# A change to a kernel

A Trainium2 kernel in Tile for eight cores. Each change is traced through the code before it is run; then its result is given, and at the end why.

## The inputs

From the reference program:

~~~python
kernel_name = 'mk_early_fusion_d1_tok_img768_r4_0cab35'
~~~

The reference program's inputs, by name, type and shape, before any split over the cores:

~~~text
x: bfloat16 [4, 3, 96, 96]
txt: bfloat16 [4, 512, 192]
L0_tok_W: bfloat16 [192, 768]
L0_tok_b: bfloat16 [192]
L0_tok_class_token: bfloat16 [1, 192]
L0_tok_pos_embedding: bfloat16 [37, 192]
L0_attn_w_qkv: bfloat16 [192, 576]
L0_attn_b_qkv: bfloat16 [576]
L0_attn_w_out: bfloat16 [192, 192]
L0_attn_b_out: bfloat16 [192]
L0_attn_w_mem: bfloat16 [192, 192]
L0_attn_b_mem: bfloat16 [192]
L0_attn_memory: bfloat16 [1, 64, 192]
L0_ffn_router_w: bfloat16 [8, 192]
L0_ffn_w1: bfloat16 [8, 192, 768]
L0_ffn_w2: bfloat16 [8, 768, 192]
~~~

## The kernel

This version passes the check below. Parts that the changes do not touch are left out, as marked.

~~~python
import numpy as np
import ml_dtypes
from concourse import bass, mybir
import concourse.tile as tile
BF = mybir.dt.bfloat16
F32 = mybir.dt.float32
AF = mybir.ActivationFunctionType
OP = mybir.AluOpType
AX = mybir.AxisListType
B = ("core_a", "core_b")
NQ = 275
NI = 19
MI = 83
EPS = 1e-5
QTS = ((0, 128), (128, 128), (256, NI))
KTS = (0, 1, 3, 4)
def input_shard_spec():
    return {"x": (B, None, None, None), "txt": (B, None, None)}
def kernel(tc, ins, outs):
    nc = tc.nc
    out = outs[0]
    groups = [list(range(8))]
    bf = ml_dtypes.bfloat16
    id_d = nc.inline_tensor(np.eye(128).astype(bf), name="id_tab")
    sel_np = np.zeros((128, 96), np.float32)
    for j in range(4):
        for t in range(NI):
            sel_np[32 * j + t, 64 + t] = 1.0
    sel_d = nc.inline_tensor(sel_np.astype(bf), name="sel_tab")
    with tc.sbuf_pool(name="sb", bufs=1) as sb, tc.psum_pool(name="ps", bufs=1) as ps, tc.manual_schedule():
        def psS(name="s"):
            return ps.tile([128, 2, 512], F32, name=name, tag="s", bufs=2)
        def psO(tag, name="o", dt=F32):
            return ps.tile([128, 512 if dt == F32 else 1024], dt, name=name, tag=tag, bufs=1)
        txt_sb = sb.tile([128, 768], BF, name="txt_sb")
        txt = ins["txt"]
        for h in range(2):
            nc.sync.dma_start(
                out=txt_sb[:, 384 * h : 384 * h + 384],
                in_=txt[0, 256 * h : 256 * h + 256, :].rearrange("(p j) c -> p (j c)", j=2),
            )
        wr = sb.tile([97, 2, 576], BF, name="wr")
        nc.scalar.dma_start(out=wr[0:96, :, :], in_=ins["L0_attn_w_qkv"].rearrange("(c p) n -> p c n", c=2))
        nc.scalar.dma_start(out=wr[96:97, 1, :], in_=ins["L0_attn_b_qkv"][:].unsqueeze(0))
        nc.scalar.preload_act_table_set("natural_log_exp_and_others")
        ident = sb.tile([128, 128], BF, name="ident")
        nc.sync.dma_start(out=ident[:], in_=id_d[:, :])
        Wt = sb.tile([96, 2, 768], BF, name="Wt")
        nc.sync.dma_start(out=Wt[:], in_=ins["L0_tok_W"].rearrange("(c p) n -> p c n", c=2))
        pat = sb.tile([36, 768], BF, name="pat")
        xi = ins["x"]
        for s_ in range(2):
            nc.sync.dma_start(
                out=pat[18 * s_ : 18 * s_ + 18, :].rearrange("n (a b) -> n a b", a=16),
                in_=xi[0, :, :, 48 * s_ : 48 * s_ + 48].rearrange("c (g a) b -> (c g) a b", a=16),
            )
        memn = sb.tile([96, 192], BF, name="memn")
        nc.sync.dma_start(out=memn[0:64, :], in_=ins["L0_attn_memory"][0, :, :])
        wmr = sb.tile([97, 2, 192], BF, name="wmr")
        nc.sync.dma_start(out=wmr[0:96, :, :], in_=ins["L0_attn_w_mem"].rearrange("(c p) n -> p c n", c=2))
        nc.sync.dma_start(out=wmr[96:97, 1, :], in_=ins["L0_attn_b_mem"][:].unsqueeze(0))
        posb = sb.tile([37, 192], BF, name="posb")
        nc.sync.dma_start(out=posb[:], in_=ins["L0_tok_pos_embedding"][:, :])
        tokb = sb.tile([37, 192], BF, name="tokb")
        nc.sync.dma_start(out=tokb[0:1, :], in_=ins["L0_tok_class_token"][:, :])
        nc.sync.dma_start(out=tokb[1:37, :], in_=ins["L0_tok_b"][:].unsqueeze(0).broadcast_to([36, 192]))
        wo = sb.tile([97, 2, 192], BF, name="wo")
        nc.sync.dma_start(out=wo[0:96, :, :], in_=ins["L0_attn_w_out"].rearrange("(c p) n -> p c n", c=2))
        nc.sync.dma_start(out=wo[96:97, 1, :], in_=ins["L0_attn_b_out"][:].unsqueeze(0))
        rwn = sb.tile([96, 192], BF, name="rwn")
        nc.gpsimd.memset(rwn[:], 0.0)
        nc.sync.dma_start(out=rwn[0:8, :], in_=ins["L0_ffn_router_w"][:, :])
        sel = sb.tile([128, 96], BF, name="sel")
        nc.sync.dma_start(out=sel[:], in_=sel_d[:, :])
        w1s = sb.tile([96, 8, 2, 768], BF, name="w1s")
        w2s = sb.tile([128, 8, 6, 192], BF, name="w2s")
        for e in range(0, 8, 2):
            for c in range(2):
                nc.sync.dma_start(
                    out=w1s[:, e : e + 2, c, :], in_=ins["L0_ffn_w1"][e : e + 2, 96 * c : 96 * c + 96, :].rearrange("e p f -> p e f")
                )
            nc.sync.dma_start(
                out=w2s[:, e : e + 2, :, :].rearrange("p e k c -> p e (k c)"),
                in_=ins["L0_ffn_w2"][e : e + 2].rearrange("e (p k) c -> p e (k c)", k=6),
# ... lines 85 to 161 stand in the diff
        def ln_stats(src, n, t, mvt):
            st = sb.tile([128, 6], F32, name="st", tag="st", bufs=3)
            nc.vector.bn_stats(st[0:n, :], src)
            nc.vector.bn_aggr(mvt[0:n, t, :], st[0:n, :])
        def ln_rstd(dst, mvt, n, t0, t1):
# ... lines 167 to 185 stand in the diff
            nc.tensor.matmul(o_, lhs(0, 96), rhs(0, 96), start=True, stop=False)
            nc.tensor.matmul(o_, lhs(1, 97), rhs(1, 97), start=False, stop=True)
        def wps(qk, g):
# ... lines 189 to 217 stand in the diff
                KT[32 * j : 32 * j + 32, g, 128 * kt : 128 * kt + 128],
# ... lines 219 to 239 stand in the diff
            for g in range(3):
                for i, kt in enumerate((0, 1, 3, 4, 2)):
                    for u in range(2):
# ... lines 243 to 261 stand in the diff
        hi = sb.tile([37, 192], F32, name="hi")
        def img_w(k, tag):
            pw = psO(tag, "pw", BF)
            for u in range(3):
                j = 3 * k + u
# ... lines 267 to 273 stand in the diff
                nc.tensor.transpose(pp[:, 36 * j : 36 * j + 36], patr[:, 128 * j : 128 * j + 128], ident[0:36, 0:36])
            nc.vector.tensor_copy(
                pT[:, :, 1:37].rearrange("p j (g s) -> p j s g", s=2),
                pp[:, 0:216].rearrange("p (j s g) -> p j s g", j=6, s=2),
            )
        def img_emb(tag):
            pt = psO(tag, "pt")
            for j in range(6):
                nc.tensor.matmul(pt[0:96, 0:192], pT[:, j, :], WT[:, j, :], start=(j == 0), stop=(j == 5))
            nc.vector.tensor_add(hi[:], pt[0:37, 0:192], hb[:])
            nc.gpsimd.tensor_copy(hib[0:37, :], hi[:])
            ln_stats(hi[:], 37, 4, mv)
        def img_ln():
            nc.vector.tensor_scalar(xni[0:37, :], hi[:], mv[0:37, 4, 0:1], rstd[0:37, 4:5], op0=OP.subtract, op1=OP.mult)
        def mem_T(tag):
            pm = psO(tag, "pm", BF)
            for c in range(2):
                nc.tensor.transpose(pm[0:96, 96 * c : 96 * c + 96], memn[:, 96 * c : 96 * c + 96], ident[0:96, 0:96])
            nc.vector.tensor_copy(mT[0:96, :, 64:128], pm[0:96, 0:192].rearrange("p (c m) -> p c m", c=2)[:, :, 0:64])
        def img_T(tag):
            pi = psO(tag, "pi", BF)
            for c in range(2):
                nc.tensor.transpose(pi[0:96, 96 * c : 96 * c + 96], xni[:, 96 * c : 96 * c + 96], ident[0:96, 0:96])
            nc.vector.tensor_copy(xT[0:96, :, 256:293], pi[0:96, 0:192].rearrange("p (c m) -> p c m", c=2)[:, :, 0:37])
        def mem_k(tag):
            k2 = psO(tag, "k2")
            for g in range(3):
                mm2c(
                    k2[:, 64 * g : 64 * g + 64],
                    lambda c, n: wm[0:n, c, 4 * g : 4 * g + 4, :].rearrange("p a b -> p (a b)"),
                    lambda c, n: mT[0:n, c, 64:128],
                )
            nc.vector.tensor_copy(KT[:, :, 320:384], k2[:, 0:192].rearrange("p (g m) -> p g m", g=3))
            for j in range(4):
                nc.gpsimd.tensor_copy(BD[32 * j : 32 * j + 32, :, j, :], KT[32 * j : 32 * j + 32, :, 320:384])
        def img_k(tag):
            k2 = psO(tag, "k2")
            for g in range(3):
                mm2c(k2[:, 64 * g : 64 * g + 37], wps(1, g), xts(256, 37))
                mm2c(k2[:, 64 * g + 40 : 64 * g + 40 + NI], wps(0, g), lambda c, n: xT[0:n, c, bass.ds(pe_h * 18 + 256, NI)])
            k2v = k2[:, 0:192].rearrange("p (g m) -> p g m", g=3)
            nc.vector.tensor_copy(KT[:, :, 256:293], k2v[:, :, 0:37])
            nc.vector.tensor_copy(QT[:, :, 256:NQ], k2v[:, :, 40 : 40 + NI])
        def k2_v(tag):
            pv = psO(tag, "pv2")
            mm2c(pv[:, 0:192], xts(256, 128), lambda c, n: wr[0:n, c, 384:576])
# ... lines 320 to 335 stand in the diff
            pM = psO(tag, "pM", BF)
            for g in range(3):
                nc.tensor.transpose(pM[:, 128 * g : 128 * g + m], Mp[0:m, qi, 4 * g : 4 * g + 4, :].rearrange("p a b -> p (a b)"), ident[0:m, 0:m])
            nc.vector.tensor_add(
                QA[:, :, q0 : q0 + qn], pM[:, 0:384].rearrange("p (g q) -> p g q", g=3)[:, :, r0 : r0 + qn], QT[:, :, q0 : q0 + qn]
            )
        rwT = sb.tile([96, 2, 8], BF, name="rwT")
        acc = sb.tile([128, 3, 192], F32, name="acc")
        mv2 = sb.tile([128, 3, 2], F32, name="mv2")
        rstd2 = sb.tile([128, 3], F32, name="rstd2")
        x2 = sb.tile([96, 2, NQ], BF, name="x2")
        def rw_prep(tag):
            pr = psO(tag, "pr", BF)
            for c in range(2):
                nc.tensor.transpose(pr[0:96, 96 * c : 96 * c + 96], rwn[:, 96 * c : 96 * c + 96], ident[0:96, 0:96])
            nc.vector.tensor_copy(rwT[:], pr[0:96, 0:192].rearrange("p (c m) -> p c m", c=2)[:, :, 0:8])
        def norm_tile(O, qi):
            q0, qn = QTS[qi]
            rec = sb.tile([128, 24], F32, name="rec", tag="rec", bufs=3)
            Ov = O[0:qn, 0:408].rearrange("p (h d) -> p h d", d=17)
            nc.vector.reciprocal(rec[0:qn, :], Ov[:, :, 16])
            on2 = sb.tile([128, 24, 16], F32, name="on2", tag="on2", bufs=2)
            nc.vector.tensor_mul(on2[0:qn], Ov[:, :, 0:16], rec[0:qn, :].unsqueeze(2).broadcast_to([qn, 24, 16]))
            on = onI if qi == 2 else sb.tile([128, 192], BF, name="on", tag="on", bufs=2)
            o4 = on2[0:qn].rearrange("p (h s) d -> p h s d", s=2)
            nc.vector.tensor_add(on[0:qn, :].rearrange("p (h d) -> p h d", h=12), o4[:, :, 0, :], o4[:, :, 1, :])
            return on
        def onT_tile(on, qi, tag):
            q0, qn = QTS[qi]
            m = 128 if qi < 2 else 96
            po = psO(tag, "po", BF)
            for c in range(2):
                nc.tensor.transpose(po[0:96, 128 * c : 128 * c + m], on[0:m, 96 * c : 96 * c + 96], ident[0:m, 0:m])
            nc.vector.tensor_copy(OnT[0:96, :, q0 : q0 + qn], po[0:96, 0:256].rearrange("p (c q) -> p c q", c=2)[:, :, 0:qn])
        def proj_tile(qi, tag):
            q0, qn = QTS[qi]
            lo, m, r0 = (q0, 128, 0) if qi < 2 else (NQ - MI, MI, 64)
            py = psO(tag, "py")
            nc.tensor.matmul(py[0:m, 0:192], OnT[0:96, 0, lo : lo + m], wo[0:96, 0, :], start=True, stop=False)
            nc.tensor.matmul(py[0:m, 0:192], OnT[0:97, 1, lo : lo + m], wo[0:97, 1, :], start=False, stop=(qi < 2))
            rs = slice(r0, r0 + qn)
            if qi == 2:
                nc.tensor.matmul(py[0:m, 0:192], selI[:, 0:MI], hib[:], start=False, stop=True)
                nc.vector.tensor_copy(acc[rs, qi, :], py[rs, 0:192])
            else:
                nc.vector.tensor_add(acc[:, qi, :], py[:, 0:192], txt_sb[:, bass.ds(dv_h * 384 + 192 * qi, 192)])
            st = sb.tile([128, 6], F32, name="st", tag="st", bufs=3)
            nc.vector.bn_stats(st[rs, :], acc[rs, qi, :])
            nc.vector.bn_aggr(mv2[rs, qi, :], st[rs, :])
        IR = slice(64, 64 + NI)
        def rows(qi):
            return slice(0, 128) if qi < 2 else IR
        def ln2_rstd(qi):
            rs = rows(qi)
            nc.scalar.activation(rstd2[rs, qi : qi + 1], mv2[rs, qi, 1:2], AF.Ln, bias=epsb[rs, :])
            nc.scalar.activation(rstd2[rs, qi : qi + 1], rstd2[rs, qi : qi + 1], AF.Exp, scale=-0.5)
        def ln2_apply(qi):
            rs = rows(qi)
            nc.vector.tensor_scalar(xn2[rs, qi, :], acc[rs, qi, :], mv2[rs, qi, 0:1], rstd2[rs, qi : qi + 1], op0=OP.subtract, op1=OP.mult)
        def x2_tile(qi, tag):
            q0, qn = QTS[qi]
            px = psO(tag, "px", BF)
            for c in range(2):
                nc.tensor.transpose(px[0:96, 128 * c : 128 * c + 128], xn2[:, qi, 96 * c : 96 * c + 96], ident[:])
            r0 = 0 if qi < 2 else 64
            nc.vector.tensor_copy(x2[:, :, q0 : q0 + qn], px[0:96, 0:256].rearrange("p (c q) -> p c q", c=2)[:, :, r0 : r0 + qn])
        rt = {}
        def router_mm(qi, tag):
            q0, qn = QTS[qi]
            rs = rows(qi)
            lo, m = (q0, 128) if qi < 2 else (NQ - MI, MI)
            pl = psO(tag, "pl")
            for c in range(2):
                nc.tensor.matmul(pl[0:m, 0:8], x2[:, c, lo : lo + m], rwT[:, c, :], start=(c == 0), stop=(c == 1))
            t8 = sb.tile([128, 8], F32, name="t8", tag="t8", bufs=3)
            nm = sb.tile([128, 1], F32, name="nm", tag="nm", bufs=3)
            lg = sb.tile([128, 8], F32, name="lg", tag="lg", bufs=3)
            nc.vector.tensor_copy(lg[rs, :], pl[rs, 0:8])
            nc.vector.max(t8[rs, :], lg[rs, :])
            nc.vector.tensor_scalar_mul(nm[rs, :], t8[rs, 0:1], -1.0)
            rt[qi] = (t8, nm, lg)
        def router_exp(qi):
            rs = rows(qi)
            t8, nm, lg = rt[qi]
            ex = sb.tile([128, 8], F32, name="ex", tag="ex", bufs=3)
            sm1 = sb.tile([128, 1], F32, name="sm1", tag="sm1", bufs=3)
            nc.scalar.activation(ex[rs, :], lg[rs, :], AF.Exp, bias=nm[rs, :], accum_out=sm1[rs, :])
            rt[qi] = (t8, lg, ex, sm1)
        def router_gate(qi):
            rs = rows(qi)
            t8, lg, ex, sm1 = rt[qi]
# ... lines 427 to 529 stand in the diff
        gb = sb.tile([128, 8, NI], F32, name="gb")
        hTs = {}
        def mm1_unit(e, m2):
            hT = hTs[e]
            s = psS("h1")
            for u in range(2):
                m = 2 * m2 + u
                for c in range(2):
                    w = w1s[:, e, c, :].rearrange("p (f k) -> p k f", k=6)[:, m, :]
                    nc.tensor.matmul(s[:, u, 0:NQ], w, x2[:, c, :], start=(c == 0), stop=(c == 1))
            nc.scalar.activation(hT[:, 2 * m2 : 2 * m2 + 2, :], s[:, :, 0:NQ], AF.Gelu_apprx_tanh)
        def gate_img(e):
            nc.vector.tensor_mul(
                hI[:, e, :, 0:NI], hTs[e][:, :, 256:NQ], gb[:, e, :].unsqueeze(1).broadcast_to([128, 6, NI])
            )
        def mm2(e):
            hT = hTs[e]
            y = psO(("oA", "oB")[e % 2], "y")
            for qi in range(2):
                for k in range(6):
                    nc.tensor.matmul(y[:, 192 * qi : 192 * qi + 192], hT[:, k, 128 * qi : 128 * qi + 128], w2s[:, e, k, :], start=(k == 0), stop=(k == 5))
            dst = res if e == 7 else acc
            for qi in range(2):
                nc.vector.scalar_tensor_tensor(dst[:, qi, :], y[:, 192 * qi : 192 * qi + 192], gate[:, qi, e : e + 1], acc[:, qi, :], op0=OP.mult, op1=OP.add)
        yI = psO("oI", "yI")
        def mm2_img(e0, e1):
            for e in range(e0, e1):
                for k in range(6):
                    n = 6 * e + k
                    j = n % 4
                    nc.tensor.matmul(
                        yI[32 * j : 32 * j + 32, 0:192], hI[:, e, k, :], w2s[:, e, k, :],
                        start=(n < 4), stop=(n >= 44), tile_position=(0, 32 * j),
                    )
        for e in range(8):
            hTs[e] = sb.tile([128, 6, NQ], BF, name="hT", tag="hT", bufs=3)
            for m2 in range(3):
                mm1_unit(e, m2)
            if e == 0:
                gp = psO("m", "gp")
                nc.tensor.matmul(gp[:, 0 : 8 * NI], onesI[:], gd[:].rearrange("p e t -> p (e t)"), start=True, stop=True)
                nc.vector.tensor_copy(gb[:].rearrange("p e t -> p (e t)"), gp[:, 0 : 8 * NI])
# ... lines 572 to 574 left out
            if e == 6:
                mm2_img(0, 6)
        mm2_img(6, 8)
        yIs = sb.tile([128, 192], BF, name="yIs")
        nc.vector.tensor_copy(yIs[:], yI[:, 0:192])
        mm2(7)
        yi = psO("m", "yi")
        nc.tensor.matmul(yi[0:96, 0:192], sel[:], yIs[:], start=True, stop=True)
        resI = sb.tile([128, 192], BF, name="resI")
        nc.vector.tensor_add(res[IR, 2, :], yi[IR, 0:192], acc[IR, 2, :])
        every = sb.tile([128, 8, 576], BF, name="every")
        with tc.collective(replica_groups=groups, shared_outs=[every[:]], sems=1) as cc:
            (recv,) = cc.sems
            inc = cc.remote_dma_broadcast_einops(every[:], res[:].rearrange("p a b -> p (a b)"), remote_sem=recv, repeat="R p f -> S p R f")
            cc.wait_inc(recv, inc, acquire=[every[:]])
        for b in range(4):
            eng = nc.sync if b % 2 == 0 else nc.scalar
            for h in range(2):
                r = 2 * b + h
                eng.dma_start(
                    out=out[b, 37 + 256 * h : 37 + 256 * h + 256, :].rearrange("(p j) c -> p j c", j=2),
                    in_=every[:, r, 0:384].rearrange("p (j c) -> p j c", j=2),
                )
                i0 = h
                nc.gpsimd.dma_start(
                    out=out[b, 18 * h + i0 : 18 * h + NI, :],
                    in_=every[64 + i0 : 64 + NI, r, 384:576],
                )
~~~

## The check

Each version is built for the chip and then run in the instruction-level simulator with its race detector on. The run must end, and the outputs must be finite and agree with the reference within bounds. A version can fail by a data race, a semaphore race, a deadlock, NaN or inf, wrong values, a read of memory that it has not written, or a refusal by the build. The simulator fills memory that was never written with NaN and refuses most reads of bytes that still belong to an earlier tile. Tile gives a tile its slot at its first write; tiles of one tag take their slots in the order in which the code first writes them, while other ready work may be reordered; a deadlock over slots is found when the kernel is built.

## Change 1, to the kernel above

~~~diff
--- before.py
+++ after.py
@@ -85,77 +85,82 @@
             )
         pe_h = nc.tensor.snap(nc.tensor.partition_id() % 2)
         dv_h = nc.vector.snap(nc.vector.partition_id() % 2)
+        def zero(eng, ap):
+            eng.memset(ap.bitcast(F32), 0.0)
+        zt = sb.tile([128, 512], BF, name="zt")
+        zero(nc.vector, zt[:])
         epsb = sb.tile([128, 1], F32, name="epsb")
         nc.vector.memset(epsb[:], EPS)
+        zero(nc.vector, wr[96:97, 0, :])
+        QBD = sb.tile([128, 3, 4, 256], BF, name="QBD")
+        for g in range(3):
+            zero(nc.vector, QBD[:, g].rearrange("p j q -> p (j q)"))
         wp = sb.tile([97, 2, 2, 12, 32], BF, name="wp")
-        nc.gpsimd.memset(wr[96:97, 0, :], 0.0)
-        nc.gpsimd.memset(wp[:, :, 0], 0.0)
-        nc.gpsimd.memset(wp[:, :, 1], 0.0)
+        zero(nc.gpsimd, wp[:].rearrange("p a b h d -> p (a b h d)"))
         nc.gpsimd.memset(wp[96:97, 1, 1, :, 17:18], 1.0)
         xT = sb.tile([97, 2, 640], BF, name="xT")
-        nc.gpsimd.memset(xT[96:97, :, :], 1.0)
-        for qk, eng in ((0, nc.gpsimd), (1, nc.gpsimd)):
-            src = wr[:, :, 192 * qk : 192 * qk + 192].rearrange("p c (h d) -> p c h d", h=12)
-            if qk == 0:
-                eng.tensor_scalar_mul(wp[:, :, 0, :, 0:16], src, 0.25)
-            else:
-                nc.gpsimd.tensor_copy(wp[:, :, 1, :, 0:16], src)
+        nc.gpsimd.memset(xT[96:97, 1, :], 1.0)
         KT = sb.tile([128, 3, 640], BF, name="KT")
-        V = sb.tile([128, 4, 12, 17], BF, name="V")
-        nc.gpsimd.memset(V[:, :, :, 16:17], 1.0)
-        nc.gpsimd.memset(KT[:, :, 293:320], 0.0)
-        nc.gpsimd.memset(xT[0:96, :, 293:384], 0.0)
+        patr = sb.tile([36, 768], BF, name="patr")
         pT = sb.tile([128, 6, 96], BF, name="pT")
         nc.gpsimd.memset(pT[:, :, 0:1], 0.0)
         nc.gpsimd.memset(pT[:, :, 37:96], 0.0)
-        patr = sb.tile([36, 768], BF, name="patr")
+        nc.gpsimd.memset(KT[:, :, 293:320], 0.0)
+        nc.gpsimd.memset(xT[0:96, :, 293:384], 0.0)
+        V = sb.tile([128, 4, 12, 17], BF, name="V")
+        nc.gpsimd.memset(V[:, :, :, 16:17], 1.0)
+        zero(nc.gpsimd, memn[64:96, :])
+        mT = sb.tile([97, 2, 128], BF, name="mT")
+        nc.gpsimd.memset(mT[:, :, 0:64], 0.0)
+        nc.gpsimd.memset(mT[96:97, 1, 64:128], 1.0)
         nc.gpsimd.tensor_copy(
             patr[:].rearrange("n (i a b) -> n i a b", i=3, a=16),
             pat[:].rearrange("n (a i b) -> n i a b", a=16, i=3),
         )
-        memp = memn
-        nc.gpsimd.memset(memn[64:96, :], 0.0)
-        mT = sb.tile([97, 2, 128], BF, name="mT")
-        nc.gpsimd.memset(mT[:, :, 0:64], 0.0)
-        nc.gpsimd.memset(mT[96:97, :, 64:128], 1.0)
         wm = sb.tile([97, 2, 12, 32], BF, name="wm")
-        nc.gpsimd.memset(wm[:], 0.0)
+        zero(nc.gpsimd, wm[:].rearrange("p a h d -> p (a h d)"))
         nc.gpsimd.memset(wm[96:97, 1, :, 16:17], 1.0)
-        nc.gpsimd.memset(wmr[96:97, 0, :], 0.0)
+        zero(nc.gpsimd, wmr[96:97, 0, :])
         nc.gpsimd.tensor_copy(wm[:, :, :, 0:16], wmr[:].rearrange("p c (h d) -> p c h d", h=12))
         hb = sb.tile([37, 192], F32, name="hb")
         nc.gpsimd.tensor_add(hb[:], posb[:], tokb[:])
         BD = sb.tile([128, 3, 4, 64], BF, name="BD")
-        nc.gpsimd.memset(BD[:], 0.0)
+        zero(nc.gpsimd, BD[:].rearrange("p g j m -> p (g j m)"))
         xni = sb.tile([96, 192], BF, name="xni")
-        nc.gpsimd.memset(xni[:], 0.0)
+        zero(nc.gpsimd, xni[:])
         hib = sb.tile([96, 192], BF, name="hib")
-        nc.gpsimd.memset(hib[:], 0.0)
+        zero(nc.gpsimd, hib[:])
         Mp = sb.tile([128, 3, 12, 32], BF, name="Mp")
-        nc.gpsimd.memset(Mp[:], 0.0)
+        zero(nc.gpsimd, Mp[:].rearrange("p q h d -> p (q h d)"))
         Vk2 = sb.tile([128, 12, 34], BF, name="Vk2")
-        nc.gpsimd.memset(Vk2[:], 0.0)
+        zero(nc.gpsimd, Vk2[:].rearrange("p h d -> p (h d)"))
         nc.gpsimd.memset(Vk2[0:37, :, 16:17], 1.0)
         nc.gpsimd.memset(Vk2[64:128, :, 33:34], 1.0)
         OnT = sb.tile([97, 2, NQ], BF, name="OnT")
-        nc.gpsimd.memset(OnT[96:97, :, :], 1.0)
         selI = sb.tile([96, 96], BF, name="selI")
-        nc.gpsimd.memset(selI[:], 0.0)
-        PI = sb.tile([128, 60 * NI + 64], BF, name="PI")
-        nc.gpsimd.memset(PI[:, 60 * NI :], 0.0)
+        PI = sb.tile([128, 60 * NI + 112], BF, name="PI")
         hI = sb.tile([128, 8, 6, 32], BF, name="hI")
-        nc.gpsimd.memset(hI[:], 0.0)
         onesI = sb.tile([96, 128], BF, name="onesI")
-        nc.gpsimd.memset(onesI[:], 1.0)
         gd = sb.tile([96, 8, NI], BF, name="gd")
-        nc.gpsimd.memset(gd[:], 0.0)
         gate = sb.tile([128, 3, 8], F32, name="gate")
         xn2 = sb.tile([128, 3, 192], BF, name="xn2")
-        nc.gpsimd.memset(xn2[:, 2, :], 0.0)
         res = sb.tile([128, 3, 192], BF, name="res")
-        nc.gpsimd.memset(res[:, 2, :], 0.0)
         onI = sb.tile([96, 192], BF, name="onI")
-        nc.gpsimd.memset(onI[:], 0.0)
+        def late_consts():
+            nc.gpsimd.memset(OnT[96:97, 1, :], 1.0)
+            zero(nc.gpsimd, selI[:])
+            zero(nc.gpsimd, PI[:, 60 * NI :])
+            zero(nc.gpsimd, onI[:])
+            zero(nc.gpsimd, xn2[:, 2, :])
+            nc.gpsimd.memset(gd[:], 0.0)
+            nc.gpsimd.memset(onesI[:], 1.0)
+            zero(nc.gpsimd, res[:, 2, :])
+            zero(nc.gpsimd, hI[:].rearrange("p e k t -> p (e k t)"))
+        def dummies(n, cols=512):
+            d = psS("dum")
+            for i in range(n):
+                nc.tensor.matmul(d[:, i % 2, 0:cols], zt[:, 0:128], zt[:, 0:cols], start=True, stop=True)
+        dummies(20)
         mv = sb.tile([128, 5, 2], F32, name="mv")
         rstd = sb.tile([128, 5], F32, name="rstd")
         xn = sb.tile([128, 4, 192], BF, name="xn")
@@ -167,19 +172,30 @@
             nc.scalar.activation(dst[0:n, t0:t1], mvt[0:n, t0:t1, 1], AF.Ln, bias=epsb[0:n, :])
             nc.scalar.activation(dst[0:n, t0:t1], dst[0:n, t0:t1], AF.Exp, scale=-0.5)
         for h in range(2):
+            sts = []
             for t in (2 * h, 2 * h + 1):
-                ln_stats(txt_sb[:, 192 * t : 192 * t + 192], 128, t, mv)
+                st = sb.tile([128, 6], F32, name="st", tag="st", bufs=4)
+                nc.vector.bn_stats(st[:], txt_sb[:, 192 * t : 192 * t + 192])
+                sts.append(st)
+            for t in (2 * h, 2 * h + 1):
+                nc.vector.bn_aggr(mv[:, t, :], sts[t % 2][:])
             ln_rstd(rstd, mv, 128, 2 * h, 2 * h + 2)
+        nc.vector.tensor_copy(
+            wp[:, :, :, :, 0:16].rearrange("p c s h d -> p c (s h) d"), wr[:, :, 0:384].rearrange("p c (h d) -> p c h d", d=16)
+        )
         for h in range(2):
             for t in (2 * h, 2 * h + 1):
                 nc.vector.tensor_scalar(xn[:, t, :], txt_sb[:, 192 * t : 192 * t + 192], mv[:, t, 0:1], rstd[:, t : t + 1], op0=OP.subtract, op1=OP.mult)
         for h in range(2):
-            pa = psO(("oA", "oI")[h], "pa", BF)
+            pa = psO(("oA", "oB")[h], "pa", BF)
             for u in range(2):
                 for c in range(2):
                     nc.tensor.transpose(pa[0:96, 256 * c + 128 * u : 256 * c + 128 * u + 128], xn[:, 2 * h + u, 96 * c : 96 * c + 96], ident[:])
-            nc.vector.tensor_copy(xT[0:96, 0, 384 * h : 384 * h + 256], pa[0:96, 0:256])
-            nc.scalar.copy(xT[0:96, 1, 384 * h : 384 * h + 256], pa[0:96, 256:512])
+            dst = xT[0:96, :, 384 * h : 384 * h + 256]
+            if h == 0:
+                nc.scalar.copy(dst, pa[0:96, 0:512].rearrange("p (c q) -> p c q", c=2))
+            else:
+                nc.vector.tensor_copy(dst, pa[0:96, 0:512].rearrange("p (c q) -> p c q", c=2))
         QT = sb.tile([128, 3, NQ], BF, name="QT")
         QA = sb.tile([128, 3, NQ], BF, name="QA")
         def mm2c(o_, lhs, rhs):
@@ -189,29 +205,27 @@
             return lambda c, n: wp[0:n, c, qk, 4 * g : 4 * g + 4, :].rearrange("p a b -> p (a b)")
         def xts(a, n_):
             return lambda c, n: xT[0:n, c, a : a + n_]
-        def qk_text(g):
-            kq = psS("kq")
-            mm2c(kq[:, 0, 0:256], wps(0, g), lambda c, n: xT[0:n, c, bass.ds(pe_h * 384, 256)])
+        def qk_text(g, tq, tk):
+            pq = psO(tq, "pq")
+            pk = psO(tk, "pk")
             for hh in range(2):
-                mm2c(kq[:, 1, 256 * hh : 256 * hh + 256], wps(1, g), xts(384 * hh, 256))
-            nc.scalar.copy(QT[:, g, 0:256], kq[:, 0, 0:256])
-            if g == 0:
-                nc.vector.tensor_copy(KT[:, g, 0:256], kq[:, 1, 0:256])
-                nc.vector.tensor_copy(KT[:, g, 384:640], kq[:, 1, 256:512])
-            else:
-                nc.vector.tensor_copy(
-                    KT[:, g, :].rearrange("p (a b) -> p a b", b=128).rearrange("p a b -> p a b")[:, 0:2, :], kq[:, 1, 0:256].rearrange("p (a b) -> p a b", b=128)
-                )
-                nc.vector.tensor_copy(KT[:, g, 384:640], kq[:, 1, 256:512])
+                mm2c(pk[:, 256 * hh : 256 * hh + 256], wps(1, g), xts(384 * hh, 256))
+                if hh == 0:
+                    mm2c(pq[:, 0:256], wps(0, g), lambda c, n: xT[0:n, c, bass.ds(pe_h * 384, 256)])
+            nc.scalar.copy(QT[:, g, 0:256], pq[:, 0:256])
+            nc.vector.tensor_copy(KT[:, g, 0:256], pk[:, 0:256])
+            nc.vector.tensor_copy(KT[:, g, 384:640], pk[:, 256:512])
+            for j in range(4):
+                nc.vector.tensor_copy(QBD[32 * j : 32 * j + 32, g, j, :], QT[32 * j : 32 * j + 32, g, 0:256])
         def v_text(i, tag):
             pv = psO(tag, "pv")
             for u in range(2):
                 kt = KTS[i + u]
                 mm2c(pv[:, 192 * u : 192 * u + 192], xts(128 * kt, 128), lambda c, n: wr[0:n, c, 384:576])
             nc.vector.tensor_copy(V[:, i : i + 2, :, 0:16], pv[:, 0:384].rearrange("p (u h d) -> p u h d", u=2, h=12))
-        PA = sb.tile([128, 12, 5, 128], BF, name="PA")
-        PB = sb.tile([128, 12, 5, 128], BF, name="PB")
-        PIv = PI[:, 0 : 60 * NI].rearrange("p (h k q) -> p h k q", h=12, k=5)
+        PA = sb.tile([128, 3, 5, 4, 128], BF, name="PA")
+        PB = sb.tile([128, 3, 5, 4, 128], BF, name="PB")
+        PIv = PI[:, 0 : 60 * NI].rearrange("p (x j q) -> p j x q", x=15, j=4)
         def s_block(dst, kt, g, j, q0, qn, qsrc):
             nc.tensor.matmul(
                 dst,
@@ -219,21 +233,22 @@
                 qsrc[32 * j : 32 * j + 32, g, q0 : q0 + qn],
                 start=True, stop=True, tile_position=(32 * j, 0),
             )
-        def unit(P, q0, g, jj, qsrc):
+        def unit(P, q0, g, part):
             s = psS("su")
-            for i, kt in enumerate(KTS):
-                for u in range(2):
-                    s_block(s[:, u, 128 * i : 128 * i + 128], kt, g, 2 * jj + u, q0, 128, qsrc)
-            h = 4 * g + 2 * jj
-            nc.scalar.activation(P[:, h : h + 2, 0:4, :].rearrange("p h k q -> p h (k q)"), s[:], AF.Exp)
+            for i in range(2):
+                kt = KTS[2 * part + i]
+                nc.tensor.matmul(s[:, i, :], KT[:, g, 128 * kt : 128 * kt + 128], QBD[:, g, :, q0 : q0 + 128], start=True, stop=True)
+            nc.scalar.activation(
+                P[:, g, 2 * part : 2 * part + 2].rearrange("p k j q -> p k (j q)"), s[:], AF.Exp, scale=0.25
+            )
         def unit2(P, q0, jj):
             s = psS("su2")
             for g in range(3):
                 for u in range(2):
                     s_block(s[:, u, 128 * g : 128 * g + 128], 2, g, 2 * jj + u, q0, 128, QA)
             nc.scalar.activation(
-                P[:, :, 4, :].rearrange("p (g j) q -> p j g q", g=3)[:, 2 * jj : 2 * jj + 2, :, :],
-                s[:, :, 0:384].rearrange("p u (g q) -> p u g q", g=3), AF.Exp,
+                P[:, :, 4].rearrange("p g j q -> p j g q")[:, 2 * jj : 2 * jj + 2],
+                s[:, :, 0:384].rearrange("p u (g q) -> p u g q", g=3), AF.Exp, scale=0.25,
             )
         def unitI(jj, qsrc):
             s = psS("suI")
@@ -243,19 +258,20 @@
                         o_ = NI * (5 * g + i)
                         s_block(s[:, u, o_ : o_ + NI], kt, g, 2 * jj + u, 256, NI, QA if kt == 2 else qsrc)
             nc.scalar.activation(
-                PIv.rearrange("p (g j) k q -> p j g (k q)", g=3)[:, 2 * jj : 2 * jj + 2],
-                s[:, :, 0 : 15 * NI].rearrange("p u (g x) -> p u g x", g=3), AF.Exp,
+                PIv[:, 2 * jj : 2 * jj + 2],
+                s[:, :, 0 : 15 * NI].rearrange("p u (x q) -> p u x q", x=15), AF.Exp, scale=0.25,
             )
         def pv_block(O, P, h, idx):
             rhs = V[:, idx, h, :] if idx < 4 else Vk2[:, h, :]
             n = 17 if idx < 4 else 34
+            g, j = h // 4, h % 4
             if P is PI:
-                a = NI * (5 * h + idx)
-                lhs, m = PI[:, a : a + MI], MI
+                a = NI * ((5 * g + idx) * 4 + j)
+                lhs = PI[:, a : a + 128]
             else:
-                lhs, m = P[:, h, idx, :], 128
+                lhs = P[:, g, idx, j, :]
             nc.tensor.matmul(
-                O[0:m, 34 * h : 34 * h + n], lhs, rhs,
+                O[:, 34 * h : 34 * h + n], lhs, rhs,
                 start=(h == 0 and idx == 0), stop=(idx == 4), skip_group_check=True,
             )
         WT = sb.tile([128, 6, 192], BF, name="WT")
@@ -267,7 +283,7 @@
                 for c in range(2):
                     o_ = 192 * u + 96 * c
                     nc.tensor.transpose(pw[:, o_ : o_ + 96], Wt[:, c, 128 * j : 128 * j + 128], ident[0:96, 0:96])
-            nc.vector.tensor_copy(WT[:, 3 * k : 3 * k + 3, :], pw[:, 0:576].rearrange("p (u c) -> p u c", u=3))
+            nc.scalar.copy(WT[:, 3 * k : 3 * k + 3, :], pw[:, 0:576].rearrange("p (u c) -> p u c", u=3))
         def img_p(tag):
             pp = psO(tag, "pp", BF)
             for j in range(6):
@@ -320,16 +336,17 @@
             mm2c(pv[:, 192:384], lambda c, n: mT[0:n, c, :], lambda c, n: wmr[0:n, c, :])
             nc.vector.tensor_copy(Vk2[0:37, :, 0:16], pv[0:37, 0:192].rearrange("p (h d) -> p h d", h=12))
             nc.vector.tensor_copy(Vk2[64:128, :, 17:33], pv[64:128, 192:384].rearrange("p (h d) -> p h d", h=12))
-        def mem_max(qi):
+        def mem_max(qi, tags):
             q0, qn = QTS[qi]
             lo, m, r0 = (q0, 128, 0) if qi < 2 else (NQ - 96, 96, 96 - NI)
-            sm = psS("sm")
-            smf = sm[:].rearrange("p a b -> p (a b)")
-            for g in range(3):
-                nc.tensor.matmul(smf[0:m, 256 * g : 256 * g + 256], QT[:, g, lo : lo + m], BD[:, g, :, :].rearrange("p a b -> p (a b)"), start=True, stop=True)
-            nc.vector.tensor_reduce(
-                Mp[0:m, qi, :, 16], smf[0:m, 0:768].rearrange("p (h m) -> p h m", h=12), axis=AX.X, op=OP.max, negate=True
-            )
+            for half in range(2):
+                sm = psO(tags[half], "sm")
+                for g, j0, j1 in (((0, 0, 4), (1, 0, 2)), ((1, 2, 4), (2, 0, 4)))[half]:
+                    o_ = 64 * (4 * g + j0 - 6 * half)
+                    nc.tensor.matmul(sm[0:m, o_ : o_ + 64 * (j1 - j0)], QT[:, g, lo : lo + m], BD[:, g, j0:j1, :].rearrange("p a b -> p (a b)"), start=True, stop=True)
+                nc.vector.tensor_reduce(
+                    Mp[0:m, qi, 6 * half : 6 * half + 6, 16], sm[0:m, 0:384].rearrange("p (h m) -> p h m", h=6), axis=AX.X, op=OP.max, negate=True
+                )
         def mem_shift(qi, tag):
             q0, qn = QTS[qi]
             m, r0 = (128, 0) if qi < 2 else (96, 96 - NI)
@@ -427,103 +444,94 @@
             nc.vector.reciprocal(sm1[rs, :], sm1[rs, :])
             nc.vector.tensor_scalar(lg[rs, :], lg[rs, :], t8[rs, 1:2], sm1[rs, :], op0=OP.is_ge, op1=OP.mult)
             nc.vector.tensor_mul(gate[rs, qi, :], lg[rs, :], ex[rs, :])
-        qk_text(0)
-        unit(PA, 0, 0, 0, QT)
-        unit(PA, 0, 0, 1, QT)
-        qk_text(1)
-        unit(PA, 0, 1, 0, QT)
-        v_text(0, "oB")
+        def pvs(O, P, hs, idxs):
+            for h in hs:
+                for i in idxs:
+                    pv_block(O, P, h, i)
+        R4 = range(4)
+        img_w(0, "oI")
+        qk_text(0, "m", "oA")
+        img_w(1, "oB")
+        unit(PA, 0, 0, 0)
+        unit(PA, 0, 0, 1)
+        qk_text(1, "oI", "m")
+        unit(PA, 0, 1, 0)
+        qk_text(2, "oA", "oB")
+        unit(PA, 0, 1, 1)
+        v_text(0, "oI")
         v_text(2, "m")
-        unit(PA, 0, 1, 1, QT)
-        qk_text(2)
+        late_consts()
+        unit(PA, 0, 2, 0)
+        img_p("oB")
+        mem_T("oI")
         O_A = psO("oA", "O_A")
-        def pv2h(O, P, h, idxs):
-            for hh in (h, h + 1):
-                for i in idxs:
-                    pv_block(O, P, hh, i)
-        R4 = range(4)
-        pv2h(O_A, PA, 0, R4)
-        mem_T("oI")
-        mem_k("m")
-        unit(PA, 0, 2, 0, QT)
-        pv2h(O_A, PA, 2, R4)
-        img_w(0, "oB")
-        img_w(1, "oI")
-        unit(PA, 0, 2, 1, QT)
-        pv2h(O_A, PA, 4, R4)
-        img_p("m")
-        mem_max(0)
-        img_emb("oI")
-        unit(PB, 128, 0, 0, QT)
-        pv2h(O_A, PA, 6, R4)
+        pvs(O_A, PA, range(0, 4), R4)
+        unit(PA, 0, 2, 1)
+        img_emb("m")
+        mem_k("oB")
+        pvs(O_A, PA, range(4, 8), R4)
+        unit(PB, 128, 0, 0)
         ln_rstd(rstd, mv, 37, 4, 5)
         img_ln()
+        mem_max(0, ("oI", "m"))
+        unit(PB, 128, 0, 1)
+        img_T("oB")
+        pvs(O_A, PA, range(8, 12), R4)
+        unit(PB, 128, 1, 0)
+        img_k("oI")
         mem_shift(0, "m")
-        unit(PB, 128, 0, 1, QT)
-        pv2h(O_A, PA, 8, R4)
-        img_T("oI")
-        img_k("m")
-        mem_max(1)
-        nc.vector.tensor_copy(selI[0:37, 0:NI] if False else selI[0:37, 64 : 64 + NI], ident[0:37, bass.ds(dv_h * 18, NI)])
-        unit(PB, 128, 1, 0, QT)
-        pv2h(O_A, PA, 10, R4)
-        k2_v("oI")
+        k2_v("oB")
+        unit(PB, 128, 1, 1)
+        nc.vector.tensor_copy(selI[0:37, 64 : 64 + NI], ident[0:37, bass.ds(dv_h * 18, NI)])
+        mem_max(1, ("oI", "m"))
+        unit2(PA, 0, 0)
+        mem_max(2, ("oI", "m"))
+        unit2(PA, 0, 1)
         O_B = psO("oB", "O_B")
-        mem_shift(1, "m")
-        pv2h(O_B, PB, 0, R4)
-        unit2(PA, 0, 0)
-        mem_max(2)
-        unit2(PA, 0, 1)
+        pvs(O_B, PB, range(0, 4), R4)
+        mem_shift(1, "oI")
+        unit(PB, 128, 2, 0)
         mem_shift(2, "m")
-        pv2h(O_B, PB, 2, R4)
-        unit(PB, 128, 1, 1, QT)
-        for h in range(12):
-            pv_block(O_A, PA, h, 4)
+        pvs(O_A, PA, range(12), (4,))
         onA = norm_tile(O_A, 0)
-        unit(PB, 128, 2, 0, QT)
-        pv2h(O_B, PB, 4, R4)
+        unit(PB, 128, 2, 1)
+        rw_prep("oI")
         onT_tile(onA, 0, "m")
-        rw_prep("oI")
-        unit(PB, 128, 2, 1, QT)
-        proj_tile(0, "m")
-        pv2h(O_B, PB, 6, R4)
+        pvs(O_B, PB, range(4, 8), R4)
+        unitI(0, QT)
+        proj_tile(0, "oA")
+        unitI(1, QT)
+        pvs(O_B, PB, range(8, 12), R4)
         ln2_rstd(0)
         ln2_apply(0)
-        unitI(0, QT)
-        pv2h(O_B, PB, 8, R4)
-        x2_tile(0, "oA")
-        unitI(1, QT)
+        unit2(PB, 128, 0)
         O_I = psO("oI", "O_I")
-        router_mm(0, "m")
-        pv2h(O_B, PB, 10, R4)
-        unit2(PB, 128, 0)
-        for h in range(0, 12):
-            for i in range(5):
-                pv_block(O_I, PI, h, i)
+        pvs(O_I, PI, range(12), range(5))
+        unit2(PB, 128, 1)
         onIv = norm_tile(O_I, 2)
-        unit2(PB, 128, 1)
+        x2_tile(0, "m")
+        router_mm(0, "oA")
         router_exp(0)
-        router_gate(0)
+        pvs(O_B, PB, range(12), (4,))
         onT_tile(onIv, 2, "m")
-        for h in range(12):
-            pv_block(O_B, PB, h, 4)
         onB = norm_tile(O_B, 1)
-        onT_tile(onB, 1, "oI")
-        proj_tile(1, "m")
-        ln2_rstd(1)
         proj_tile(2, "oA")
         ln2_rstd(2)
+        onT_tile(onB, 1, "oI")
+        ln2_apply(2)
+        x2_tile(2, "m")
+        proj_tile(1, "oB")
+        ln2_rstd(1)
+        router_gate(0)
+        router_mm(2, "oA")
         ln2_apply(1)
-        ln2_apply(2)
-        x2_tile(1, "oB")
-        x2_tile(2, "oI")
+        router_exp(2)
+        x2_tile(1, "oI")
         router_mm(1, "m")
-        router_mm(2, "oA")
         router_exp(1)
-        router_exp(2)
         nc.scalar.preload_act_table(AF.Gelu_apprx_tanh)
+        router_gate(2)
         router_gate(1)
-        router_gate(2)
         nc.vector.tensor_mul(
             gd[IR], gate[IR, 2, :].unsqueeze(2).broadcast_to([NI, 8, NI]), ident[IR, IR].unsqueeze(1).broadcast_to([NI, 8, NI])
         )
~~~

### Trace

Step 1. The diff, hunk by hunk.
- Lines 85-161: adds `zero` (memset through a float32 view), `zt`, `QBD`, `late_consts` and `dummies(20)` on tag "s". It writes the ones rows of xT, mT and OnT for chunk 1 only, drops the 0.25 on q, and grows PI from +64 to +112 columns.
- Lines 167-189: statistics through `st` with bufs=4; one vector copy fills wp; `pa` uses oA/oB.
- Lines 189-219: `qk_text` takes two tags, fills QBD; PA/PB become [128, 3, 5, 4, 128]; PIv is reordered.
- Lines 219-267: `unit` uses QBD, Exp takes scale=0.25, `pv_block` uses the new indices and 128 columns for PI.
- Lines 267-336: the WT copy moves to ScalarE; `mem_max` is split into halves over two tags.
- Lines 427-529: the whole issue order is rewritten.

Step 2. Are the float32 views whole words? Free sizes are 512 (zt), 576 (wr row), 1024 (QBD[g]), 1536 (wp), 768 (wm, BD), 192 (memn, wmr row, xni, hib, onI, xn2[:, 2, :], res[:, 2, :]), 1152 (Mp), 408 (Vk2), 96 (selI), 1536 (hI). All are even. `PI[:, 60 * NI :]` starts at element 1140, byte 2280, a multiple of 4, and holds 112 elements. The Trainium skill asks only for a start at a multiple of the element size, so these are legal.

Step 3. Do the narrowed ones rows leave something unwritten? `mm2c` reads `lhs(0, 96)` and `lhs(1, 97)`, so row 96 of chunk 0 is never read in xT or mT. `proj_tile` reads `OnT[0:96, 0, ...]` and `OnT[0:97, 1, ...]`. Row 96 is closed. The copy into wp reads `wr[:, :, 0:384]` over 97 rows and both chunks; row 96 of chunk 0 is written by `zero(nc.vector, wr[96:97, 0, :])`, the rest by the two DMAs.

Step 4. Does dropping 0.25 change the result? Every Exp in `unit`, `unit2` and `unitI` now has `scale=0.25`. The maximum in Mp comes from unscaled q, and QA = q plus that shift, so exp(0.25·(s − max)) equals the old value. Consistent.

Step 5. `unit` with QBD. For j=0..3, `QBD[32j:32j+32, g, j, :]` receives QT; the rest is zero from the vector memsets, so one matmul yields four heads side by side. part=0 covers KTS 0,1 and part=1 covers 3,4; P[:, g, idx, j] in `pv_block` uses the same indices. Output is 512 fp32, one bank. The rhs is [128, 4, 128] against a flat 512 output: equal counts; whether the builder compares the dimensions is not printed.

Step 6. PI. Writer: x = 5g+i, at column (x·4 + j)·19. Reader: a = 19·((5g+idx)·4+j). First trip a=0; a middle trip h=5, idx=2 gives (7·4+1)·19=551; last is h=11, idx=4: (14·4+3)·19=1121, and 1121+128=1249, inside 1252. Columns past 1140 are zeroed in `late_consts`. The 112 columns close this.

Step 7. `mem_max` halves. half 0: g=0 at 0..256, g=1 j0..2 at 256..384. half 1: g=1 j2..4 at 64·(6−6)=0, g=2 at 128..384. Mp heads 0..5 and 6..11 follow. For qi=2, lo=179 reads QT 179..274, whose image part `img_k` wrote earlier.

Step 8. Slots. Tag "s": 2 slots of 2 banks plus oA, oB, oI, m makes 8 banks. O_A takes oA after pq of `qk_text(2, "oA", "oB")` and keeps it until `norm_tile(O_A, 0)`; between them only oB, oI and m are taken. O_B takes oB after `k2_v("oB")` and keeps it until `norm_tile(O_B, 1)`; meanwhile oA, oI and m serve. O_I holds oI until `norm_tile(O_I, 2)`, with m and oA used after. No tag is asked for while its holder waits on later work, so no cycle appears. Tag "st" is asked for with bufs=4 and bufs=3; the pages' silence on mixed counts settles nothing, and the Trainium skill does not say.

Step 9. Exp inputs and PV order. Heads 0..3 of PA follow both units of g=0; 4..7 follow `unit(PA, 0, 1, 1)`; 8..11 follow `unit(PA, 0, 2, 1)`. `unit2(PA, 0, 0)` follows `mem_shift(0, "m")`, `img_k` and `mem_k`. `unitI` follows `mem_shift(2, "m")`. The first matmul into each O has start set and clears that bank's bits; later disjoint columns overwrite, as the PSUM page describes.

Step 10. The tail was reordered: who writes the operands of tile 2? The new lines are, in order,
`onT_tile(onIv, 2, "m")`, `onB = norm_tile(O_B, 1)`, `proj_tile(2, "oA")`, `ln2_rstd(2)`, `onT_tile(onB, 1, "oI")`.
In `proj_tile`, qi=2 gives lo = 275−83 = 192 and m = 83, so the matmul reads `OnT[0:96, 0, 192:275]` and `OnT[0:97, 1, 192:275]`. Writers of OnT rows 0:96: `onT_tile(onA, 0)` writes columns 0..127, `onT_tile(onIv, 2)` writes 256..274, and `onT_tile(onB, 1)` writes 128..255. The last is issued after the read. `late_consts` writes only `OnT[96:97, 1, :]`. Hence columns 192..255 of rows 0:96 are unwritten at the read.

Step 11. Could a schedule save it? `onT_tile(onB, 1)` follows in code; its transposes are on TensorE behind the projection matmuls, whose written order `tc.manual_schedule()` keeps. The vector copy that fills 128..255 needs those transposes, so it always comes later. The old order had `onT_tile(onB, 1, "oI")` before `proj_tile(2, "oA")`; the change lost that.

Step 12. Does the garbage matter, given only rows 64..82 of py are used? Stationary columns 0..63 produce output rows 0..63, which `acc[rs, ...]` skips, so the final numbers would not take the NaN. The read itself is still of never-written bytes, which the check names as a failure.

Step 13. The same pattern again: `router_mm(2, "oA")` has lo=192 and reads `x2[:, c, 192:275]`, while `x2_tile(1, "oI")`, writer of 128..255, comes after it. A second read of unwritten columns 192..255.

Step 14. Weighing. Steps 2 to 9 found nothing certain; mixed bufs on "st" stays open. Steps 10 and 11 are certain on every schedule and met first, at the projection matmul of tile 2; step 13 would follow. The forecast is a read of never-written OnT columns; a report as NaN on the way is the nearest alternative.

Verdict before the run: it reads memory that it has not written, or goes out of bounds (chance of passing: 5 in 100).

### Result

The version was refused by the build.

~~~text
AssertionError: In a pool, same tags must have the same bufs, align_bytes and offset, but bufs 3 != 4 or align_bytes 32 != 32 or offset None != None for st
~~~

## Trying a fix

Step 8 left the counts of tag "st" open, and the message settles them: one tag of a pool must have one bufs. Of its three pairs only `bufs 3 != 4` differs; `align_bytes 32 != 32` and `offset None != None` agree. The changed statistics loop makes "st" with `bufs=4` and is traced first. `ln_stats`, first called from `img_emb("m")`, still says `bufs=3`, and so does `proj_tile`, called later. The new `bufs=4` line set it off. A repair can give all three the same count; raising both old lines keeps the four slots that the change asked for. Steps 10 to 13 also found reads of unwritten columns 192..255 of OnT and x2, which this refusal hid. Zeroing them in `late_consts` keeps the new issue order.

~~~diff
--- before.py
+++ after.py
@@ -149,4 +149,6 @@
         def late_consts():
             nc.gpsimd.memset(OnT[96:97, 1, :], 1.0)
+            nc.gpsimd.memset(OnT[0:96, :, 192:256], 0.0)
+            nc.gpsimd.memset(x2[:, :, 192:256], 0.0)
             zero(nc.gpsimd, selI[:])
             zero(nc.gpsimd, PI[:, 60 * NI :])
@@ -166,5 +168,5 @@
         xn = sb.tile([128, 4, 192], BF, name="xn")
         def ln_stats(src, n, t, mvt):
-            st = sb.tile([128, 6], F32, name="st", tag="st", bufs=3)
+            st = sb.tile([128, 6], F32, name="st", tag="st", bufs=4)
             nc.vector.bn_stats(st[0:n, :], src)
             nc.vector.bn_aggr(mvt[0:n, t, :], st[0:n, :])
@@ -397,5 +399,5 @@
             else:
                 nc.vector.tensor_add(acc[:, qi, :], py[:, 0:192], txt_sb[:, bass.ds(dv_h * 384 + 192 * qi, 192)])
-            st = sb.tile([128, 6], F32, name="st", tag="st", bufs=3)
+            st = sb.tile([128, 6], F32, name="st", tag="st", bufs=4)
             nc.vector.bn_stats(st[rs, :], acc[rs, qi, :])
             nc.vector.bn_aggr(mv2[rs, qi, :], st[rs, :])
~~~

All three "st" lines now name four slots, at 24 more bytes of data per partition before padding. The zeros are issued before `proj_tile(2, "oA")` and `router_mm(2, "oA")`, and the later copies into columns 128..255 wait for those reads, so no cycle forms. What was zero only reaches output rows 0..63, which nobody reads. Left open is whether the builder takes the [128, 4, 128] operand of `unit` against a flat 512 output. Chance of passing: 77 in 100.

The patched version passed the check.

The run confirms that one count on every printed "st" request lets the kernel build, that the builder takes the operand of `unit`, and that the patched version passes; it was not run on a chip. The `bufs` edits cure the refusal and keep four slots. They give up one more slot's space. The two memsets were not tested alone, so their need is not proven; they add Pool work and make later copies wait. Setting the new loop line to `bufs=3` is another place to mend.

## Why change 1 failed

The rule is in the message: in a pool, same tags must have the same bufs. It is asserted while the kernel is built, so no order of execution can avoid it.

In the kernel before the change the loop called `ln_stats`, so every printed `st` request had the same count. The change inlined that request into the loop and gave the copy a count of its own.

The reads of columns 192 to 255 are no second fault shown by a run: the version that makes them was never run without the zeros.

On a chip. The build refuses this version, so no program exists and nothing reaches a chip.

The trace in hindsight. Step 8 found the exact pair, "Tag "st" is asked for with bufs=4 and bufs=3", then left it open, and step 14 kept it out of the forecast. One tag shares one set of `bufs` slots, so two counts on one tag have no consistent meaning. Step 14 was therefore wrong that steps 2 to 9 held nothing certain and that the `OnT` read is met first: a refusal by the build precedes any simulated read.

The orders quoted in steps 10, 11 and 13 hold in the code: `proj_tile(2, "oA")` precedes `onT_tile(onB, 1, "oI")`, and `router_mm(2, "oA")` precedes `x2_tile(1, "oI")`. Both reach back to column 192. Whether these reads would fail was not run: the patched version zeroes columns 192 to 255 of `OnT` and `x2` in `late_consts`, ahead of both, and keeps the new order.

To carry over. When a change adds or inlines a tile request on an existing tag, compare its `bufs`, `align_bytes` and `offset` with every other request for that tag in the pool. A mismatch is refused while the kernel is built, ahead of any fault in the data.
